# A change to a kernel

A Trainium2 kernel in Tile for eight cores. Each change is traced through the code before it is run; then its result is given, and at the end why.

## The inputs

From the reference program:

~~~python
kernel_name = 'mk_rec_standalone_d1_rec_r8_8570af'
_drawn_inputs = setup_float32
def setup_float32(seed: int=0):
    np.random.seed(seed)
    _w = jnp.asarray
    def _rec_inputs():
        import jax
        import jax.numpy as jnp
        _rk = jax.random.key(0)
        r_x = -0.000611745 + 1.00059 * jax.random.normal(jax.random.fold_in(_rk, 1), (512, 39, 32), jnp.float32)
        return r_x
    r_x = _rec_inputs()
    def _L0_rec_setup():
        import jax, jax.numpy as jnp
        import numpy as np
        LAYER_SIZE = [200, 200, 200]
        SPLIT_HALF = True
        key = jax.random.key(0)
        ks = jax.random.split(key, 8)
        B, F0, D = (256, 39, 32)
        field_nums = [F0]
        for i, s in enumerate(LAYER_SIZE):
            field_nums.append(s // 2 if SPLIT_HALF and i != len(LAYER_SIZE) - 1 else s)
        inp = {'x': jax.random.normal(ks[0], (B, F0, D), dtype=jnp.float32)}
        for i, s in enumerate(LAYER_SIZE):
            fan_in = field_nums[i] * F0
            scale = float(np.sqrt(6.0 / (fan_in + s)))
            inp[f'W{i}'] = jax.random.uniform(ks[1 + i], (fan_in, s), dtype=jnp.float32, minval=-scale, maxval=scale)
            inp[f'b{i}'] = jnp.zeros((s,), dtype=jnp.float32)
        return inp
    _L0_rec_all = _L0_rec_setup()
    _L0_rec_in = {k: v for k, v in _L0_rec_all.items() if k in ('W0', 'W1', 'W2', 'b0', 'b1', 'b2')}
    del _L0_rec_all
    return {'r_x': r_x, 'L0_rec_W0': _L0_rec_in['W0'], 'L0_rec_W1': _L0_rec_in['W1'], 'L0_rec_W2': _L0_rec_in['W2'], 'L0_rec_b0': _L0_rec_in['b0'], 'L0_rec_b1': _L0_rec_in['b1'], 'L0_rec_b2': _L0_rec_in['b2']}
def setup_float32(seed=0):
    import zlib
    import numpy as np
    out = dict(_drawn_inputs(seed))
    spreads = {'L0_rec_b0': (0.0, 0.1), 'L0_rec_b1': (0.0, 0.1), 'L0_rec_b2': (0.0, 0.1)}
    factors = {}
    for name, (base, spread) in spreads.items():
        noise = np.random.default_rng([zlib.crc32(name.encode()), seed]).standard_normal(out[name].shape)
        drawn = base * np.exp(spread * noise) if base else spread * noise
        out[name] = jnp.asarray(drawn.astype(out[name].dtype))
    for name, factor in factors.items():
        out[name] = (out[name] * factor).astype(out[name].dtype)
    return out
def setup_inputs():
    return {k: jnp.asarray(v).astype(jnp.bfloat16) for k, v in setup_float32(0).items()}
~~~

## The kernel

This version passes the check below.

~~~python
from contextlib import ExitStack
import ml_dtypes
import numpy as np
import concourse.bass as bass
from concourse import mybir
from concourse.masks import make_identity
BF = mybir.dt.bfloat16
F32 = mybir.dt.float32
MUL = mybir.AluOpType.mult
ADD = mybir.AluOpType.add
RELU = mybir.ActivationFunctionType.Relu
COPY = mybir.ActivationFunctionType.Copy
ET = mybir.EngineType
NB = 64
T = 512
NG = 4
F = 39
SUB = T // 128
NWARM = 16
LEAD = 10
NH = 5
def input_shard_spec():
    return {"r_x": (("core_a", "core_b", "hbm"), None, None)}
def l0_tables():
    lab = [c // 2 if c % 2 == 0 else 7 + c // 2 for c in range(13)]
    sel = np.zeros((117, 7, 117), np.float32)
    msk = np.zeros((117, 13), np.float32)
    idx = np.zeros((117, 9), np.uint32)
    for p in range(117):
        k, m = divmod(p, F)
        pi = lab[m % 13]
        for t in range(7):
            ina = t <= pi <= t + 6
            c = 2 * t if ina else (2 * t + 1 if t < 6 else 2 * pi + 1)
            n = 13 * k + c
            sel[n, t, p] = 1.0
            same = lab[c] == pi
            if t < 6:
                msk[p, t if ina else 6 + t] = 0.5 if same else 1.0
            else:
                msk[p, 12] = 0.0 if same else 1.0
                idx[p, 0] = m * F + n
                idx[p, 1] = n * F + m
            idx[p, 2 + t] = n * NG + 3
    return sel.reshape(117, 7 * 117).astype(ml_dtypes.bfloat16), msk, idx
def kernel(tc, ins, outs):
    nc = tc.nc
    x, out = ins["r_x"], outs[0]
    W = [ins["L0_rec_W0"], ins["L0_rec_W1"], ins["L0_rec_W2"]]
    B = [ins["L0_rec_b0"], ins["L0_rec_b1"], ins["L0_rec_b2"]]
    NT_ = NB * 32
    xd = nc.dram_tensor("xd", [40, NT_], BF)
    xr = xd[0:F, :].rearrange("m (g t) -> (m g) t", t=T)
    hd = [[nc.dram_tensor(f"hd{l}_{g}", [100, T], BF) for g in range(NG)] for l in range(2)]
    sel_np, msk_np, idx_np = l0_tables()
    selc = nc.inline_tensor(sel_np, "selc")
    idxc = nc.inline_tensor(idx_np, "idxc")
    mskc = nc.inline_tensor(msk_np, "mskc")
    SP, AC, PL = nc.sync, nc.scalar, nc.gpsimd
    with ExitStack() as es:
        con = es.enter_context(tc.tile_pool(name="con", bufs=1))
        zp = es.enter_context(tc.tile_pool(name="zp", bufs=7))
        z0p = es.enter_context(tc.tile_pool(name="z0p", bufs=14))
        wk = es.enter_context(tc.tile_pool(name="wk", bufs=4))
        pa = es.enter_context(tc.tile_pool(name="pa", bufs=4, space=bass.MemoryType.PSUM))
        pt = es.enter_context(tc.tile_pool(name="pt", bufs=3, space=bass.MemoryType.PSUM))
        po = es.enter_context(tc.tile_pool(name="po", bufs=1, space=bass.MemoryType.PSUM))
        ident = con.tile([128, 128], BF, name="ident")
        ones4 = con.tile([128, 188], BF, name="ones4")
        sel = con.tile([117, 7 * 117], BF, name="sel")
        msk = con.tile([117, 13], F32, name="msk")
        idx = con.tile([117, 9], mybir.dt.uint32, name="idx")
        XB = con.tile([117, 7, T], BF, name="XB")
        XA = con.tile([117, NT_], BF, name="XA")
        X = con.tile([128, 10, NT_], BF, name="X")
        XR = con.tile([64, NT_], BF, name="XR")
        WN = con.tile([117, 12, 200], BF, name="WN")
        WT = con.tile([117, 12, 200], BF, name="WT")
        WE = con.tile([117, 6, 200], BF, name="WE")
        GN = con.tile([117, 200], BF, name="GN")
        GT = con.tile([117, 200], BF, name="GT")
        gscr = con.tile([1, 1], BF, name="gscr")
        warm = con.tile([128, 256], BF, name="warm")
        W0 = con.tile([128, 7, 200], BF, name="W0")
        WL = [con.tile([128, 10, 3, 200], BF, name=f"WL{l}") for l in range(2)]
        WR = [con.tile([128, 200], BF, name=f"WR{l}") for l in range(2)]
        H = [con.tile([128, 3, T], BF, name=f"H{i}") for i in range(NH)]
        H9 = [con.tile([128, 3, T], BF, name=f"H9_{i}") for i in range(NH)]
        HR = [con.tile([64, T], BF, name=f"HR{i}") for i in range(NH)]
        zr = [con.tile([128, T], BF, name=f"zr{i}") for i in range(2)]
        zb = [con.tile([128, T], BF, name=f"zb{g}") for g in range(NG)]
        osum = po.tile([128, 400], F32, name="osum")
        mine = con.tile([64, 400], BF, name="mine")
        every = con.tile([64, 8, 400], BF, name="every")
        mine2 = con.tile([16, 200], BF, name="mine2")
        every2 = con.tile([16, 8, 200], BF, name="every2")
        es.enter_context(tc.manual_schedule(engines={ET.PE, ET.DVE, ET.Activation, ET.SP, ET.Pool}))
        def load_xa(g, eng):
            for mm in range(3):
                eng.dma_start(XA[F * mm:F * mm + F, g * T:(g + 1) * T].rearrange("m (b d) -> m b d", d=32),
                              x[g * T // 32:(g + 1) * T // 32].rearrange("b m d -> m b d"))
        w0 = W[0].rearrange("(m k c) o -> k m c o", k=3, c=13)
        w0t = W[0].rearrange("(k c m) o -> k m c o", k=3, c=13)
        CH = ((0, 6), (6, 12))
        def load_wn(eng):
            for k in range(3):
                eng.dma_start(WN[F * k:F * k + F, :, :], w0[k, :, 0:12, :])
        def load_wt(ch, eng):
            c0, c1 = CH[ch]
            for k in range(3):
                eng.dma_start(WT[F * k:F * k + F, c0:c1, :], w0t[k, :, c0:c1, :])
        def gather(out_ap, src, col):
            PL.indirect_dma_start(out_ap, None, src, bass.IndirectOffsetOnAxis(ap=idx[:, col:col + 1], axis=0))
        load_xa(0, SP)
        AC.dma_start(sel[:, 0:234], selc[:, 0:234])
        AC.dma_start(idx[:], idxc[:, :])
        AC.dma_start(sel[:, 234:], selc[:, 234:])
        load_wn(SP)
        AC.dma_start(msk[:], mskc[:, :])
        AC.dma_start(W0[117:118, 0, :], B[0].rearrange("(a o) -> a o", a=1))
        nc.vector.memset(warm[:], 1.0)
        for g in range(NG):
            nc.vector.memset(zb[g][96:128, :], 1.0)
        junk = wk.tile([128, 1], BF, name="junk")
        nc.scalar.activation(junk[:], warm[:, 0:1], COPY)
        def warm_pe(k):
            for _ in range(k):
                nc.tensor.matmul(osum[:, 0:256], warm[:, 0:128], warm[:], start=True, stop=True)
        warm_pe(NWARM)
        make_identity(nc, ident[:])
        PL.memset(ones4[:], 0.0)
        for c in range(4):
            PL.memset(ones4[32 * c:32 * c + 32, 60 + c:61 + c], 1.0)
        load_wt(0, SP)
        load_xa(1, SP)
        load_wt(1, SP)
        SP.dma_start(xd[0:F, :].rearrange("m (b d) -> m b d", d=32), x.rearrange("b m d -> m b d"))
        for k in range(3):
            SP.dma_start(XA[F * k:F * k + F, 2 * T:], xd[0:F, 2 * T:])
        gather(GN[:], W[0][:, :], 0)
        gather(GT[:], W[0][:, :], 1)
        PL.memset(XR[32:64, :], 1.0)
        for i in range(2):
            nc.vector.memset(WR[i][:], 0.0)
            nc.vector.memset(zr[i][64:128, :], 0.0)
        for i in range(NH):
            PL.memset(HR[i][32:64, :], 1.0)
        def bc(ap, n, reps):
            return ap.rearrange("c (o t) -> o c t", o=1).to_broadcast([n, ap.shape[0], ap.shape[1]])
        def rep(ap, n):
            return ap.rearrange("c (o t) -> c o t", o=1).to_broadcast([ap.shape[0], n, ap.shape[1]])
        def load_X(t0, t1, eng):
            for g in range(4):
                eng.dma_start(X[32 * g:32 * g + 32, 0:9, t0:t1], bc(xd[g:36:4, t0:t1], 32, 9))
            eng.dma_start(X[0:96, 9, t0:t1], rep(xd[36:39, t0:t1], 32))
            eng.dma_start(X[96:128, 9, t0:t1], xd[0:32, t0:t1])
            eng.dma_start(XR[0:39, t0:t1], xd[0:F, t0:t1])
            eng.dma_start(XR[39:60, t0:t1],
                          xd[32:39, t0:t1].rearrange("c (o t) -> o c t", o=1).to_broadcast([3, 7, t1 - t0]))
        def load_W(l, eng, step):
            w = W[l + 1]
            for j0 in range(0, 9, step):
                for g in range(4):
                    eng.dma_start(
                        WL[l][32 * g:32 * g + 32, j0:j0 + step, :, :],
                        w.rearrange("(m n) o -> m n o", n=100)[4 * j0 + g:4 * (j0 + step):4, 0:96, :]
                        .rearrange("j (q i) o -> q j (i o)", i=3))
            eng.dma_start(
                WL[l][0:96, 9, :, :],
                w.rearrange("(m n) o -> m n o", n=100)[36:39, 0:96, :].rearrange("m (q i) o -> m q (i o)", i=3))
            eng.dma_start(
                WL[l][96:128, 9, :, :],
                w.rearrange("(m n) o -> m n o", n=100)[0:32, 96:99, :].rearrange("m i o -> m (i o)"))
            eng.dma_start(WR[l][0:39, :], w.rearrange("(m n) o -> m n o", n=100)[:, 99, :])
            eng.dma_start(WR[l][39:60, :], w.rearrange("(m n) o -> n m o", n=100)[96:99, 32:39, :])
            eng.dma_start(WR[l][60:61, :], B[l + 1].rearrange("(a o) -> a o", a=1))
        load_X(0, T, SP)
        load_W(0, SP, 9)
        def gate(ap):
            PL.tensor_copy(gscr[:], ap)
        after = {(0, 2): lambda: load_X(T, 2 * T, PL), (1, 0): lambda: load_W(1, PL, 9),
                 (1, 1): lambda: load_X(2 * T, 3 * T, PL), (2, 0): lambda: load_X(3 * T, 4 * T, PL)}
        first = [True]
        zc = [0]
        def accs():
            return [pa.tile([128, 2, 200], F32, name="acc", tag="acc") for _ in range(SUB // 2)]
        def mm4(acc, ztile, K, wap, k, nk):
            for s in range(SUB):
                nc.tensor.matmul(
                    acc[s // 2][:, s % 2, :], ztile[0:K, s * 128:(s + 1) * 128], wap,
                    start=(k == 0 and s % 2 == 0), stop=(k == nk - 1), skip_group_check=True)
        hcnt = [0]
        hcur = {}
        def relu(l, g, acc):
            rr = []
            last = l == 2 and g == NG - 1
            for a in range(SUB // 2):
                r = wk.tile([128, 2, 200], BF, name="r", tag="r")
                if last and a == 1:
                    nc.scalar.activation(r[:, 0, :], acc[a][:, 0, :], RELU)
                    nc.vector.tensor_scalar_max(r[:, 1, :], acc[a][:, 1, :], 0.0)
                else:
                    nc.scalar.activation(r[:], acc[a][:], RELU)
                rr.append(r)
            return rr
        def finish(l, g, rr, last):
            if l < 2:
                tp = pt.tile([128, T], BF, name="tp", tag="tp")
                for s in range(SUB):
                    nc.tensor.transpose(tp[0:100, s * 128:(s + 1) * 128], rr[s // 2][:, s % 2, 0:100], ident[:])
                ht = wk.tile([128, T], BF, name="ht", tag="ht")
                nc.scalar.activation(ht[0:100, :], tp[0:100, :], COPY)
                h = hd[l][g]
                SP.dma_start(h[:, :], ht[0:100, :])
            if (l, g) in after:
                gate(rr[0][0:1, 0, 0:1])
                after[(l, g)]()
            lo, w = (100, 100) if l < 2 else (0, 200)
            if last:
                osum2 = pt.tile([128, 200], F32, name="osum2", tag="tp")
                for s in range(SUB):
                    nc.tensor.matmul(osum2[:], ones4[:, 60 - 4 * s:188 - 4 * s], rr[s // 2][:, s % 2, :],
                                     start=(s == 0), stop=(s == SUB - 1))
                return osum2
            for s in range(SUB):
                gs = g * SUB + s
                nc.tensor.matmul(
                    osum[:, 100 * l:100 * l + w], ones4[:, 60 - 4 * gs:188 - 4 * gs],
                    rr[s // 2][:, s % 2, lo:200], start=first[0],
                    stop=(l == 2 and g == NG - 2 and s == SUB - 1), skip_group_check=True)
                first[0] = False
            if l == 2 and g == NG - 2:
                gather1()
            if l < 2:
                b = hcnt[0] % NH
                hcnt[0] += 1
                for r in range(4):
                    SP.dma_start(H[b][32 * r:32 * r + 32, :, :], h[0:96, :].rearrange("(q i) t -> q i t", i=3))
                SP.dma_start(H9[b][96:128, :, :], bc(h[96:99, :], 32, 3))
                SP.dma_start(HR[b][0:39, :], h[99:100, :].to_broadcast([39, T]))
                SP.dma_start(HR[b][39:60, :], rep(h[96:99, :], 7))
                hcur[(l, g)] = b
        TO = (6, 0, 1, 2, 3, 4, 5)
        seq = [(g, t) for g in range(2) for t in TO] + [(g, t) for g in range(2, 4) for t in range(7)]
        zs, half = {}, {}
        def za(k):
            for _ in range(k):
                n = len(half)
                if n == 28:
                    return
                g, t = seq[n]
                if g == 3:
                    half[(g, t)] = XB[:, t, :]
                    continue
                ps = pt.tile([128, T], F32, name="ps", tag="tp")
                nc.tensor.matmul(ps[0:117, :], sel[:, 117 * t:117 * t + 117], XA[0:117, g * T:(g + 1) * T],
                                 start=True, stop=True)
                if n % 3 > 0 if n < 14 else n % 2:
                    xb = wk.tile([128, T], BF, name="xb", tag="xb")
                    nc.scalar.activation(xb[0:117, :], ps[0:117, :], COPY)
                    ps = xb
                half[(g, t)] = ps
        def zm(k):
            for _ in range(k):
                n = len(zs)
                if n == 28:
                    return
                g, t = seq[n]
                z = zb[g] if t == 0 else z0p.tile([128, T], BF, name="z0", tag="z0")
                (PL if n % 3 == 2 and n < 14 else nc.vector).tensor_tensor(
                    z[0:117, :], XA[0:117, g * T:(g + 1) * T], half[(g, t)][0:117, :], MUL)
                zs[(g, t)] = z
        def fold_add(ch):
            c0, c1 = CH[ch]
            nc.vector.tensor_tensor(WN[:, c0:c1, :], WN[:, c0:c1, :], WT[:, c0:c1, :], ADD)
        def fold_scale(ch):
            for t in range(3 * ch, 3 * ch + 3):
                nc.scalar.activation(WE[:, t, :], WN[:, 2 * t, :], COPY, scale=msk[:, t:t + 1])
        def fold_comb(ch):
            for t in range(3 * ch, 3 * ch + 3):
                nc.vector.scalar_tensor_tensor(
                    W0[0:117, t, :], WN[:, 2 * t + 1, :], msk[:, 6 + t:7 + t], WE[:, t, :], MUL, ADD)
        def fold6():
            nc.vector.scalar_tensor_tensor(W0[0:117, 6, :], GN[:], msk[:, 12:13], GT[:], MUL, ADD)
        pend = []
        def flush():
            return finish(*pend.pop(0)) if pend else None
        def allgather(dst, src):
            with tc.collective(replica_groups=[list(range(8))], shared_outs=[dst[:]], sems=1) as cc:
                (recv,) = cc.sems
                inc = cc.remote_dma_broadcast_einops(dst[:], src[:], remote_sem=recv, repeat="R p f -> S p R f")
                cc.wait_inc(recv, inc, acquire=[dst[:]])
        o3 = out.rearrange("(r p) f -> p r f", r=8)
        def gather1():
            nc.scalar.activation(mine[:], osum[0:64, :], COPY)
            allgather(every, mine)
            SP.dma_start(o3[:, :, 0:200], every[:, :, 0:200])
            SP.dma_start(o3[0:48, :, 200:400], every[0:48, :, 200:400])
        def layer(l, g):
            acc = accs()
            t0 = g * T
            b = hcur[(l - 1, g)]
            for j in range(10):
                z = zp.tile([128, 3, T], BF, name="z", tag="z")
                for p0, p1, hh in ((0, 128, H),) if j < 9 else ((0, 96, H), (96, 128, H9)):
                    nc.vector.tensor_tensor(
                        z[p0:p1], X[p0:p1, j:j + 1, t0:t0 + T].to_broadcast([p1 - p0, 3, T]), hh[b][p0:p1], MUL)
                for i in range(3):
                    mm4(acc, z[:, i, :], 128, WL[l - 1][:, j, i, :], 3 * j + i, 31)
                if j == 0:
                    flush()
            z = zr[zc[0] % 2]
            zc[0] += 1
            nc.vector.tensor_tensor(z[0:64, :], XR[0:64, t0:t0 + T], HR[b][0:64, :], MUL)
            mm4(acc, z, 128, WR[l - 1][:, :], 30, 31)
            pend.append((l, g, relu(l, g, acc), l == 2 and g == NG - 1))
        acc, cnt = {}, {}
        def lm(g, c):
            if g not in acc:
                acc[g], cnt[g] = accs(), 0
            K = 118 if c == 0 else 117
            mm4(acc[g], zs[(g, c)], K, W0[0:K, c, :], cnt[g], 7)
            cnt[g] += 1
            if cnt[g] == 7:
                pend.append((0, g, relu(0, g, acc[g]), False))
        for n in range(6):
            za(1)
            warm_pe(1)
            zm(1)
            if n == 3:
                fold6()
        fold_add(0)
        fold_scale(0)
        za(1)
        lm(0, 6)
        warm_pe(2)
        za(1)
        zm(1)
        fold_comb(0)
        zm(1)
        fold_add(1)
        mo = [(0, 0), (0, 1), (0, 2), (1, 6), (1, 0), (1, 1), (1, 2)] + [(g, c) for g in range(2) for c in range(3, 6)]
        mo += [(g, c) for g in range(2, 4) for c in range(7)]
        for n, (g, c) in enumerate(mo):
            lm(g, c)
            za(1)
            if n == 0:
                fold_scale(1)
            if n == 2:
                fold_comb(1)
            zm(1)
            if n == 4:
                for t in range(7):
                    gather(XB[:, t, :], xr, 2 + t)
            if (g, c) in ((1, 4), (2, 2), (3, 2)):
                flush()
        order = [(1, 0), (1, 1), (2, 0), (1, 2), (2, 1), (1, 3), (2, 2), (2, 3)]
        for l, g in order:
            layer(l, g)
        osum2 = flush()
        nc.vector.tensor_copy(mine2[:], osum2[0:16, :])
        allgather(every2, mine2)
        SP.dma_start(o3[48:64, :, 200:400], every2[:])
~~~

## The check

Each version is built for the chip and then run in the instruction-level simulator with its race detector on. The run must end, and the outputs must be finite and agree with the reference within bounds. A version can fail by a data race, a semaphore race, a deadlock, NaN or inf, wrong values, a read of memory that it has not written, or a refusal by the build. The simulator fills memory that was never written with NaN and refuses most reads of bytes that still belong to an earlier tile. Tile gives a tile its slot at its first write; tiles of one tag take their slots in the order in which the code first writes them, while other ready work may be reordered; a deadlock over slots is found when the kernel is built.

## Change 1, to the kernel above

~~~diff
--- before.py
+++ after.py
@@ -25,7 +25,7 @@
     lab = [c // 2 if c % 2 == 0 else 7 + c // 2 for c in range(13)]
     sel = np.zeros((117, 7, 117), np.float32)
     msk = np.zeros((117, 13), np.float32)
-    idx = np.zeros((117, 9), np.uint32)
+    idx = np.zeros((117, 2), np.uint32)
     for p in range(117):
         k, m = divmod(p, F)
         pi = lab[m % 13]
@@ -41,7 +41,6 @@
                 msk[p, 12] = 0.0 if same else 1.0
                 idx[p, 0] = m * F + n
                 idx[p, 1] = n * F + m
-            idx[p, 2 + t] = n * NG + 3
     return sel.reshape(117, 7 * 117).astype(ml_dtypes.bfloat16), msk, idx
 def kernel(tc, ins, outs):
     nc = tc.nc
@@ -50,7 +49,6 @@
     B = [ins["L0_rec_b0"], ins["L0_rec_b1"], ins["L0_rec_b2"]]
     NT_ = NB * 32
     xd = nc.dram_tensor("xd", [40, NT_], BF)
-    xr = xd[0:F, :].rearrange("m (g t) -> (m g) t", t=T)
     hd = [[nc.dram_tensor(f"hd{l}_{g}", [100, T], BF) for g in range(NG)] for l in range(2)]
     sel_np, msk_np, idx_np = l0_tables()
     selc = nc.inline_tensor(sel_np, "selc")
@@ -69,8 +67,7 @@
         ones4 = con.tile([128, 188], BF, name="ones4")
         sel = con.tile([117, 7 * 117], BF, name="sel")
         msk = con.tile([117, 13], F32, name="msk")
-        idx = con.tile([117, 9], mybir.dt.uint32, name="idx")
-        XB = con.tile([117, 7, T], BF, name="XB")
+        idx = con.tile([117, 2], mybir.dt.uint32, name="idx")
         XA = con.tile([117, NT_], BF, name="XA")
         X = con.tile([128, 10, NT_], BF, name="X")
         XR = con.tile([64, NT_], BF, name="XR")
@@ -121,6 +118,9 @@
         nc.vector.memset(warm[:], 1.0)
         for g in range(NG):
             nc.vector.memset(zb[g][96:128, :], 1.0)
+        for i in range(2):
+            nc.vector.memset(WR[i][:], 0.0)
+            nc.vector.memset(zr[i][64:128, :], 0.0)
         junk = wk.tile([128, 1], BF, name="junk")
         nc.scalar.activation(junk[:], warm[:, 0:1], COPY)
         def warm_pe(k):
@@ -135,16 +135,9 @@
         load_xa(1, SP)
         load_wt(1, SP)
         SP.dma_start(xd[0:F, :].rearrange("m (b d) -> m b d", d=32), x.rearrange("b m d -> m b d"))
-        for k in range(3):
-            SP.dma_start(XA[F * k:F * k + F, 2 * T:], xd[0:F, 2 * T:])
+        PL.memset(XR[32:64, :], 1.0)
         gather(GN[:], W[0][:, :], 0)
         gather(GT[:], W[0][:, :], 1)
-        PL.memset(XR[32:64, :], 1.0)
-        for i in range(2):
-            nc.vector.memset(WR[i][:], 0.0)
-            nc.vector.memset(zr[i][64:128, :], 0.0)
-        for i in range(NH):
-            PL.memset(HR[i][32:64, :], 1.0)
         def bc(ap, n, reps):
             return ap.rearrange("c (o t) -> o c t", o=1).to_broadcast([n, ap.shape[0], ap.shape[1]])
         def rep(ap, n):
@@ -161,6 +154,9 @@
             w = W[l + 1]
             for j0 in range(0, 9, step):
                 for g in range(4):
+                    if l == 0 and g == 3:
+                        for k in range(3):
+                            eng.dma_start(XA[F * k:F * k + F, 2 * T:], xd[0:F, 2 * T:])
                     eng.dma_start(
                         WL[l][32 * g:32 * g + 32, j0:j0 + step, :, :],
                         w.rearrange("(m n) o -> m n o", n=100)[4 * j0 + g:4 * (j0 + step):4, 0:96, :]
@@ -174,8 +170,8 @@
             eng.dma_start(WR[l][0:39, :], w.rearrange("(m n) o -> m n o", n=100)[:, 99, :])
             eng.dma_start(WR[l][39:60, :], w.rearrange("(m n) o -> n m o", n=100)[96:99, 32:39, :])
             eng.dma_start(WR[l][60:61, :], B[l + 1].rearrange("(a o) -> a o", a=1))
+        load_W(0, SP, 9)
         load_X(0, T, SP)
-        load_W(0, SP, 9)
         def gate(ap):
             PL.tensor_copy(gscr[:], ap)
         after = {(0, 2): lambda: load_X(T, 2 * T, PL), (1, 0): lambda: load_W(1, PL, 9),
@@ -240,7 +236,7 @@
                 SP.dma_start(HR[b][0:39, :], h[99:100, :].to_broadcast([39, T]))
                 SP.dma_start(HR[b][39:60, :], rep(h[96:99, :], 7))
                 hcur[(l, g)] = b
-        TO = (6, 0, 1, 2, 3, 4, 5)
+        TO = (0, 1, 2, 6, 3, 4, 5)
         seq = [(g, t) for g in range(2) for t in TO] + [(g, t) for g in range(2, 4) for t in range(7)]
         zs, half = {}, {}
         def za(k):
@@ -249,9 +245,6 @@
                 if n == 28:
                     return
                 g, t = seq[n]
-                if g == 3:
-                    half[(g, t)] = XB[:, t, :]
-                    continue
                 ps = pt.tile([128, T], F32, name="ps", tag="tp")
                 nc.tensor.matmul(ps[0:117, :], sel[:, 117 * t:117 * t + 117], XA[0:117, g * T:(g + 1) * T],
                                  start=True, stop=True)
@@ -327,19 +320,16 @@
             za(1)
             warm_pe(1)
             zm(1)
-            if n == 3:
-                fold6()
         fold_add(0)
         fold_scale(0)
         za(1)
-        lm(0, 6)
-        warm_pe(2)
+        warm_pe(3)
         za(1)
         zm(1)
         fold_comb(0)
         zm(1)
         fold_add(1)
-        mo = [(0, 0), (0, 1), (0, 2), (1, 6), (1, 0), (1, 1), (1, 2)] + [(g, c) for g in range(2) for c in range(3, 6)]
+        mo = [(g, c) for g in range(2) for c in range(3)] + [(g, c) for g in range(2) for c in (6, 3, 4, 5)]
         mo += [(g, c) for g in range(2, 4) for c in range(7)]
         for n, (g, c) in enumerate(mo):
             lm(g, c)
@@ -348,10 +338,11 @@
                 fold_scale(1)
             if n == 2:
                 fold_comb(1)
+                fold6()
             zm(1)
-            if n == 4:
-                for t in range(7):
-                    gather(XB[:, t, :], xr, 2 + t)
+            if n == 9:
+                for i in range(NH):
+                    PL.memset(HR[i][32:64, :], 1.0)
             if (g, c) in ((1, 4), (2, 2), (3, 2)):
                 flush()
         order = [(1, 0), (1, 1), (2, 0), (1, 2), (2, 1), (1, 3), (2, 2), (2, 3)]
~~~

### Trace

1. The hunks, in order.
   - `l0_tables`: `idx` goes from (117, 9) to (117, 2), and the columns `2 + t` go.
   - `xr` and tile `XB` go; tile `idx` becomes [117, 2].
   - The memsets of `WR` and `zr` move up on VectorE.
   - The `XA[..., 2 * T:]` loads leave their place; the `XR` memset now precedes the two gathers; the `HR` memsets leave.
   - `load_W` gains the `XA` loads at `l == 0 and g == 3`.
   - `load_W(0, SP, 9)` now precedes `load_X(0, T, SP)`.
   - `TO` becomes (0, 1, 2, 6, 3, 4, 5).
   - `za` loses the `g == 3` branch, so tags `tp` and `xb` serve seven more tiles.
   - The prologue loses `fold6()` and `lm(0, 6)`; `warm_pe(2)` becomes 3.
   - `mo` is reordered; `fold6` goes to n == 2, the `HR` memsets to n == 9, and the `XB` gathers go.

2. `idx`. The remaining users are `gather(GN[:], W[0][:, :], 0)` and `gather(GT[:], ..., 1)`. Columns 0 and 1 are assigned in the `t == 6` branch for every p, so none stays zero by accident. Both `idxc` and the tile are 117 by 2 of uint32, and `AC.dma_start(idx[:], idxc[:, :])` precedes the gathers. No printed line uses column 2 or above, or the names `XB` and `xr`. Shapes agree.

3. `WR` and `zr`. Does the zeroing still come before the data? `WR` is cleared over 128 rows near the `zb` memsets; the rows 0:39, 39:60 and 60:61 arrive later in `load_W`. `load_W(1, ...)` is issued later still, from `after`. `zr` rows 64:128 are cleared and only `z[0:64, :]` is written in `layer`. Both tiles are declared earlier in `con`. Rows 61..127 of `WR` remain zero, so rows 61..63 of the product add nothing.

4. `XR`. The memset of rows 32:64 precedes `load_X(0, T, SP)`, which writes rows 0:39 and 39:60. Row 60 keeps 1.0 for the bias. The overlapping rows 32:39 and 39:60 are written after the memset in program order, and Tile makes the semaphore for that pair.

5. The `XA` loads. With step 9, `range(0, 9, 9)` has one trip, j0 = 0; at g == 3 the three DMAs run once. `load_W(1, PL, 9)` has l = 1 and skips them. Is `xd` written by then? `SP.dma_start(xd[0:F, :]...)` is traced earlier. The Trainium skill says that two DMAs on one queue are not ordered as to data, so the tracked dependency with its semaphore wait carries this, not the queue. Source and destination are each [39, 1024]. The first reader of `XA` columns from 2T is seq item 14, (2, 0), well after. Every such column is written: 3 × 39 = 117 partitions.

6. `za` for g == 3. Items 21..27 now take `sel` times `XA[..., 3T:4T]`, a one-hot product, thus the same row that `XB` fetched: `sel[n, t, p]` selects partition n < 39, and that is `x[n]`. For n ≥ 14 odd items go through `xb`; even items are read from PSUM by VectorE. That is one PSUM input, which is allowed.

7. Could GpSimd now meet a PSUM operand? Items for PL are n = 2, 5, 8, 11, all with n % 3 = 2, and n % 3 > 0 sends those through `xb` in SBUF. The reordered `TO` does not alter this, since the rule goes by n. Items 0 and 7, which use `zb`, fall on VectorE.

8. Keys in `zs` and `half`. Before `mo`: the loop gives za 6, zm 6; then za 7, za 8, zm 7, zm 8. Items 0..7 are (0; 0,1,2,6,3,4,5) and (1,0). At trip n, `lm` has items below 8 + n. n = 0 needs (0,0), item 0. n = 3 needs (1,0), item 7. n = 4 needs item 8 with 12 made; n = 5 item 9. n = 6 (0,6) is item 3. n = 10 (1,6) is item 10 with 18 made. n = 14 (2,0) is item 14 with 22 made. At n = 20 the count reaches 28 exactly? Trip 19 makes item 27, so later calls return at `if n == 28`. The last `lm`, (3,6), is item 27. No key is missing.

9. `W0` slices. `lm(0..1, 0..2)` at n = 0..5 read slices 0..2, made by `fold_comb(0)` in the prologue. Slice 6 is made at n == 2 and first read at n = 6. Slices 3..5 come from `fold_scale(1)` at n = 0 and `fold_comb(1)` at n = 2, and are first read at n = 7. `fold_add(1)` precedes both. Row 117 of slice 0 comes from the B[0] load, and K = 118 only at c = 0. `zb` row 117 is 1.0.

10. Slots of `z0`, 14 of them. The fifteenth tile is (2,3), item 17, written at n = 9. By then `lm` has read all six z0 tiles of g 0 and (1,1), (1,2): eight free. Each release lies earlier in the code, so no cycle forms.

11. Slots of `tp`, 3. In the prologue two items, 6 and 7, are outstanding, and item 7 is freed by its ACT copy. In `mo` each `za(1)` is followed by `zm(1)`, and `finish` comes after both. `xb` with 4 slots holds one or two.

12. Accumulators, 4 slots. g 0 takes two at n = 0 and g 1 two at n = 3. g 0 ends at n = 9 with `relu(0, 0, ...)`; g 1 at n = 13; g 2 asks at n = 14. Each tile has its own bank. The first matmul of s even has `start`, clearing the bits; s odd finds its columns clear and overwrites. `cnt` starts at 0 for c = 0, which changes only the order of a sum.

13. `HR`. Is the ones row set before `finish` writes it? The memsets stand at n == 9. The first `flush` is at (1,4), which is n = 12; `pend` then holds (0,0) from n = 9. Its DMAs write `HR[0][0:39]` and `[39:60]` after the memset, so neither data nor row 60 is spoiled. At n = 16 `pend` holds (0,1), at n = 23 (0,2); (0,3) goes in `layer(1, 0)`. `r` tiles: two per group, 4 slots, each freed by a `finish` before its fifth claim.

14. `warm_pe(3)` writes `osum` with `start=True`; it precedes n = 12, where the first real matmul carries `start=first[0]` and clears the bank. Unwritten columns are then overwritten, not added to.

15. Space shrinks by 7 KiB for `XB`. No collective or semaphore line changes. The riskiest access is the late `HR` memset against the DMA rows; `if n == 9:` ahead of the n = 12 flush closes it. A pass is forecast.

Verdict before the run: it passes the check (chance of passing: 95 in 100).

### Result

The version passed the check.

## Why change 1 passed

A near version read memory that it had not written, or went out of bounds:

~~~text
concourse.bass_interp.WorkerFailure: Worker process crashed during simulation: 1 (exit code 1), 2 (exit code 1), 3 (exit code 1), 4 (exit code 1), 5 (exit code 1), 6 (exit code 1), 7 (exit code 1), 8 (exit code 1)
Worker 1 raised RuntimeError: Attempt to read data for sbuf tensor zr0_150 (id: 41) accessed memory that's partially uninitialized
(The other workers' errors are in this exception's `raised`, and on stderr.)
~~~

From that version to this one:

~~~diff
--- before.py
+++ after.py
@@ -119,4 +119,7 @@
         for g in range(NG):
             nc.vector.memset(zb[g][96:128, :], 1.0)
+        for i in range(2):
+            nc.vector.memset(WR[i][:], 0.0)
+            nc.vector.memset(zr[i][64:128, :], 0.0)
         junk = wk.tile([128, 1], BF, name="junk")
         nc.scalar.activation(junk[:], warm[:, 0:1], COPY)
~~~

The place most likely to break is the last product of each layer. `z[0:64, :]` is all that `layer` writes into `zr`, yet `mm4(acc, z, 128, WR[l - 1][:, :], 30, 31)` hands the matmul `ztile[0:K, ...]` with K = 128. Rows 64 to 127 of `zr` therefore have one writer, `nc.vector.memset(zr[i][64:128, :], 0.0)`. `WR` is in the same position: its loads reach rows 0:39, 39:60 and 60:61, and only `nc.vector.memset(WR[i][:], 0.0)` fills rows 61 to 127.

The change deletes this loop after the gathers and writes it again after the `zb` memsets, still ahead of `load_W` and every `layer` call. The data rows of `WR` land over the zeros in traced order, and Tile orders the overlap; in `zr` the product rows and the zeroed rows are disjoint.

The near version lacks just those three lines. Its message names `zr0` as "partially uninitialized", which fits rows 64 to 127 never being written; no instruction is named, but the only line that reads `zr` is that `mm4` call. `WR` unwritten is not in the lines shown, where worker 1 stopped at `zr0`. The rule comes from the checker: a matmul's read of never-written bytes is refused, and a K = 128 matmul reads all 128 rows of both operands.

On a chip. No chip run of this version is shown, and a pass in the simulator leaves that open.

The trace in hindsight. One count is off, without effect on the verdict: step 1 gives tags `tp` and `xb` seven more tiles, but of items 21 to 27 only the odd ones, 21, 23, 25 and 27, pass through `xb`, so `xb` serves four more. The other steps hold. Step 3 decided it: "`zr` rows 64:128 are cleared and only `z[0:64, :]` is written in `layer`". It left out the K = 128 read that makes the clearing necessary. Step 15 ranked the late `HR` memset as the riskiest access. That access is sound, since n == 9 comes before the first `flush` at n = 12, but the near version failed at `zr` instead. The recounts agree: `z0` reuse starts at n = 9 with eight tiles already read, trip 19 makes item 27, and `XB` frees 7168 bytes per partition. The pass settles, for the simulator, the doubts over `xd` before `XA` and over the slots.

To carry over. When a change deletes and re-adds initialising memsets, compare the rows the later matmul reads with the rows its other writers fill, and find the surviving memset for the remainder ahead of that matmul, and ahead of those writers where it overlaps their rows.
